# Gated cross-attention followed by shared and top-2 routed experts

A Trainium2 kernel in raw Bass, and a series of changes to it. Each change is traced through the code, then its result is given.

The kernel processes 4096 tokens as 32 tiles of 128 rows. Each engine runs its own stream through `over_tiles`, which unrolls the first and last steps and puts the middle ones in a `Fori` loop. During attention the sync engine also loads `w_all` in pieces into two `stage` slots; the scalar engine copies each piece into `w_all[0]` (`s_high`), and Pool writes the remainder into `w_all[1]` (`s_split`). The shared expert then runs over the first `NT - LATE` tiles: the vector engine writes normalised rows into eight slots and computes the routing, and Pool scatters each row to its two experts' places. The routed experts follow, then the last `LATE` shared tiles interleaved with `combine`; counting semaphores order every hand-over of a slot.

## The inputs

The reference program's inputs, by name, type and shape:

~~~text
x: float32 [64, 64, 256]
ctx_1024: float32 [64, 64, 128]
g_xattn: float32 [1]
g_ffn: float32 [1]
L0_xattn_Wq: float32 [256, 256]
L0_xattn_bq: float32 [256]
L0_xattn_Wk: float32 [128, 256]
L0_xattn_bk: float32 [256]
L0_xattn_Wv: float32 [128, 256]
L0_xattn_bv: float32 [256]
L0_xattn_Wkv_dca: float32 [128, 512]
L0_xattn_bkv_dca: float32 [512]
L0_xattn_qn_w: float32 [16]
L0_xattn_qn_b: float32 [16]
L0_xattn_kn_w: float32 [16]
L0_xattn_kn_b: float32 [16]
L0_xattn_kn_dca_w: float32 [16]
L0_xattn_kn_dca_b: float32 [16]
L0_xattn_Wo: float32 [256, 256]
L0_xattn_bo: float32 [256]
L0_ffn_gate_weight: float32 [8, 256]
L0_ffn_w_gate: float32 [8, 176, 256]
L0_ffn_w_up: float32 [8, 176, 256]
L0_ffn_w_down: float32 [8, 256, 176]
L0_ffn_sw_gate: float32 [352, 256]
L0_ffn_sw_up: float32 [352, 256]
L0_ffn_sw_down: float32 [256, 352]
~~~

## The kernel

This version passes the check below. Parts that the changes do not touch are left out, as marked.

~~~python
from contextlib import ExitStack
import concourse.bass as bass
from concourse import mybir
ALU = mybir.AluOpType
ACT = mybir.ActivationFunctionType
AX = mybir.AxisListType
F32 = mybir.dt.float32
F32R = mybir.dt.float32r
I32 = mybir.dt.int32
P = 128
def gated_cross_attention_and_moe(nc, a, out):
    T, D = a["x"].shape
    W = D + 2
    NS = 64
    NQ = T // NS
    NM, ND = 48, 16
    NK = NM + ND
    HD = 16
    H = D // HD
    NT = T // P
    DC = D // P
    G = P // 32
    LATE = 8
    NX = 8
    EARLY = 4
    NG = 8
    SCALE = float(HD) ** -0.5
    RSQRT_SEED = 0x5F3759DF
    E = a["gateT"].shape[1]
    EBITS = (E - 1).bit_length()
    F = 176
    FS = 2 * F
    NE = (2 * T + E * (P - 1)) // P
    NE += -NE % 8
    CUTS = {"sh": [(k, min(k + P, FS)) for k in range(0, FS, P)], "ex": [(k, min(k + P, F)) for k in range(0, F, P)]}
    CUTS["late"] = CUTS["sh"]
    with ExitStack() as ctx:
        def sb(name, shape, dt=F32):
            return ctx.enter_context(nc.sbuf_tensor(name, shape, dt))
        def pb(name, shape, dt=F32):
            return ctx.enter_context(nc.psum_tensor(name, shape, dt))
        def sem(name):
            return ctx.enter_context(nc.semaphore(name))
        ident = sb("ident", [P, P])
        proj = [sb(f"proj_{n}", [P, 8, D], F32R) for n in "hl"]
        WQ, WKM, WVM, WKD, WVD, WO = 0, 2, 3, 4, 5, 6
# ... lines 47 to 58 left out
        WALL = a["w_all"].shape[1]
        PIECE = 384
        NPIECE = WALL // PIECE
# ... lines 62 to 76 left out
        X = sb("X", [P, NT, D])
# ... lines 78 to 84 left out
        ARENA = 10 * 1024 + 992
        arena = sb("arena", [P, ARENA])
        used = [0]
        def take(*shape, dt=F32):
            n = 1
            for d in shape:
                n *= d
            at, used[0] = used[0], used[0] + n
            assert used[0] <= ARENA
            ap = arena[:, at:at + n]
            if dt != F32:
                ap = ap.bitcast(dt)
            names = "abcde"[:len(shape)]
            return ap.rearrange("p (" + " ".join(names) + ") -> p " + " ".join(names),
                                **dict(zip(names, shape))) if len(shape) > 1 else ap
# ... lines 100 to 103 left out
        NV = 2 * H + 1
# ... lines 105 to 113 left out
        S = take(2, G, 4, NK)
# ... lines 115 to 117 left out
        PT = take(G, DC, P)
# ... lines 119 to 142 left out
        lg = take(NT, E)
        oh1 = take(NT, E)
        oh2 = take(NT, E)
        both = take(NT, E)
        pfx = take(NT, E)
        cumA = take(NT, E)
        cumB = take(NT, E)
        cand = take(NT, E)
        r1 = take(NT)
        r2 = take(NT)
        w1 = take(NT)
        w2 = take(NT)
        wsum = take(NT)
        pos1f = take(NT)
        pos2f = take(NT)
        pos = take(NT, 2, dt=I32)
        tiles_f = take(E)
        tiles_i = take(E, dt=I32)
        endA = take(E)
        endB = take(E)
        start = take(E)
        ge_end = take(NE, E)
        te_f = take(NE)
        te8 = take(NE // 8)
        te = take(NE // 8, dt=I32)
        pS = pb("pS", [P, G, 512])
        p_sc = pS[:, :, 0:256]
        p_pt = pS[:, :, 256:512]
        pQK = pb("pQK", [P, 512])
        pV = pb("pV", [P, 512])
        p_v = pV[:, 0:D]
        p_logits = pV[:, 256:256 + NT * E]
        pT = pb("pT", [P, 2, DC, P])
        p_x = pT[:, 0].rearrange("p c n -> p (c n)")
        pCO = pb("pCO", [P, 512])
        p_c = pCO[:, 0:256].rearrange("p (c n) -> p c n", c=DC)
        p_o = pCO[:, 256:512]
        s_w, s_k = sem("weights_loaded"), sem("constants_loaded")
        s_x = [sem(f"x_loaded{n}") for n in range(4)]
        s_id = sem("identity_made")
        s_ws = [sem(f"staged{n}") for n in range(2)]
        s_high, s_split = sem("weights_high"), sem("weights_split")
        s_yz, s_yh = sem("y_zeros"), sem("y_high")
# ... lines 186 to 225 left out
        def ge(eng, s, value):
            if not isinstance(value, int) or value > 0:
                eng.wait_ge(s, value)
        def settle(eng):
            eng.sem_inc(s_passed[eng], 1)
        def over_tiles(eng, step, n=NT, unroll=2, low=0, ahead=2, behind=1):
            first = max(unroll, -(-behind // unroll) * unroll)
            rounds = max(0, (n - ahead - first) // unroll)
            for i in range(low, min(first, n + max(behind, 2))):
                step(i, i % unroll)
            if rounds:
                with eng.Fori(first // unroll, first // unroll + rounds) as r:
                    for b in range(unroll):
                        step(r * unroll + b, b)
            for i in range(first + rounds * unroll, n + max(behind, 2)):
                step(i, i % unroll)
        def over_attention(eng, step):
            over_tiles(eng, step, NT, 4, -3, 4, behind=5)
        def passes(t, b, each, ring=4):
            return (t // ring) * each if isinstance(t, int) else (t - b) * (each // ring)
        def at_tile(ap, t, width=1):
            return ap[:, t * width:(t + 1) * width] if isinstance(t, int) else ap[:, bass.ds(t * width, width)]
        def real(t, n=NT):
            return not isinstance(t, int) or 0 <= t < n
        def heads(ap):
            return ap.rearrange("p (h d) -> p h d", d=HD)
        xs = nc.dram_tensor("rows_by_expert", [NE * P, W], F32, kind="Internal").ap()
        ys = nc.dram_tensor("outputs_by_token", [2 * T + 4 * P, D], F32, kind="Internal").ap()
        def row_tile(dram, t):
            return dram[t * P:(t + 1) * P] if isinstance(t, int) else dram[bass.ts(t, P)]
        bank = [pS[:, 0, :], pS[:, 1, :], pS[:, 2, :], pS[:, 3, :], pQK[:], pV[:],
                pT[:].rearrange("p a c n -> p (a c n)"), pCO[:]]
        def gate_up(k, b):
            if k != "ex":
                return bank[2 * b][:, 0:FS], bank[2 * b + 1][:, 0:FS]
            return bank[2 * b][:, 0:F], bank[2 * b][:, F:2 * F]
        p_xT, p_hT, p_y = bank[4], bank[5], bank[6]
        def with_more(step, after):
            def more(i, b):
                step(i, b)
                for f in after.get(i, ()) if isinstance(i, int) else ():
                    f()
            return more
        def ffn_pe(pe, k, n, after={}):
            U = 8
# ... lines 271 to 276 left out
            def load_expert(t, tb):
                if tb == 0:
                    r = t // 8
                    pe.reg_load(eight, te[0:1, r:r + 1] if isinstance(t, int) else te[0:1, bass.ds(r, 1)])
                pe.reg_alu(regs[tb % 4], eight, EBITS * tb, ALU.logical_shift_right)
                pe.reg_alu(regs[tb % 4], regs[tb % 4], (1 << EBITS) - 1, ALU.bitwise_and)
            def products(dst, pairs):
                last = len(pairs) - 1
                for m, ((xh, xl), (wh, wl)) in enumerate(pairs):
                    pe.matmul(dst, xh, wl, start=(m == 0), stop=False)
                    pe.matmul(dst, xl, wh, start=False, stop=False)
                    r = pe.matmul(dst, xh, wh, start=False, stop=(m == last))
                return r
            def step(i, b):
                b2, o = b % 2, 1 - b % 2
                def transpose_x(t, tb):
                    if k != "ex":
                        pe.wait_ge(s["x"], t + 1)
                        src = x2[:, tb, :] if k == "sh" else x2_late[:, tb % 4, :]
                    else:
                        r = tb % 4
                        pe.wait_ge(s_xs[r], passes(t, r, 16) + 16)
                        src = rows_in[:, r, :]
                    ge(pe, s["xl"], t)
                    for c in range(DC):
                        m = pe.transpose(p_xT[:, c * P:(c + 1) * P], src[:, c * P:(c + 1) * P], ident[:])
                    m.then_inc(s["xt"], 1)
# ... lines 304 to 341 left out
        def ffn_act(act, k, n):
            s, cuts = ffn[k], CUTS[k]
            def high_x(t, b):
                act.wait_ge(s["xt"], t + 1)
                ge(act, s["gu"], t - 1)
                act.activation(xTs[0][:, b].rearrange("p c n -> p (c n)"), p_xT[:, 0:D], ACT.Copy).then_inc(s["xh"], 1)
            def step(i, b):
                e, o = b % 2, 1 - b % 2
                if isinstance(i, int) and i == 0:
                    high_x(0, 0)
                if real(i + 1, n):
                    high_x(i + 1, o)
                if real(i - 1, n):
                    act.wait_ge(s["ht"], i)
                    ge(act, s["y"], i - 2)
                    for m, (k0, k1) in enumerate(cuts):
                        r = act.activation(hTs[0][0:k1 - k0, o, m, :], p_hT[0:k1 - k0, m * P:(m + 1) * P], ACT.Copy)
                    r.then_inc(s["hh"], 1)
                if real(i, n):
                    act.wait_ge(s["gu"], i + 1)
                    ge(act, s["h"], i - 1)
                    act.activation(sg[:, e, 0:cuts[-1][1]], gate_up(k, e)[0], ACT.Silu).then_inc(s["silu"], 1)
                if k == "ex" and real(i - 2, n):
                    act.wait_ge(s["y"], i - 1)
                    r = (b - 2) % 4
                    ge(act, s_ys[r], passes(i - 2, r, 16))
                    act.activation(y_sb[:, r, :], p_y[:, 0:D], ACT.Copy).then_inc(s["yd"], 1)
            over_tiles(act, step, n, 4)
        def ffn_dve(dve, k, n, make_x, after={}, makes=None):
            U = NX if k == "sh" else 4
            s, cuts = ffn[k], CUTS[k]
            def rest_x(t, b):
                dve.wait_ge(s["xh"], t + 1)
                ge(dve, s["gu"], t - 1)
                dve.tensor_tensor(xTs[1][:, b].rearrange("p c n -> p (c n)"), p_xT[:, 0:D],
                                  xTs[0][:, b].rearrange("p c n -> p (c n)").bitcast(F32), ALU.subtract).then_inc(s["xl"], 1)
            def step(i, b):
                e, o = b % 2, 1 - b % 2
                if isinstance(i, int) and i == 0:
                    if make_x:
                        for t in range(3):
                            make_x(t, t)
                    rest_x(0, 0)
                if real(i + 1, n):
                    rest_x(i + 1, o)
                if real(i - 1, n):
                    dve.wait_ge(s["hh"], i)
                    ge(dve, s["y"], i - 2)
                    for m, (k0, k1) in enumerate(cuts):
                        r = dve.tensor_tensor(hTs[1][0:k1 - k0, o, m, :], p_hT[0:k1 - k0, m * P:(m + 1) * P],
                                              hTs[0][0:k1 - k0, o, m, :].bitcast(F32), ALU.subtract)
                    r.then_inc(s["hl"], 1)
                if real(i, n):
                    dve.wait_ge(s["silu"], i + 1)
                    ge(dve, s["ht"], i - 1)
                    w = cuts[-1][1]
                    dve.tensor_tensor(hid[:, e, 0:w], sg[:, e, 0:w], gate_up(k, e)[1], ALU.mult).then_inc(s["h"], 1)
                if make_x and real(i + 3, makes or n):
                    make_x(i + 3, (b + 3) % U)
                if k == "ex" and real(i, n):
                    dve.wait_ge(s_xs[b], passes(i, b, 16) + 16)
                    dve.tensor_scalar(rank_off[:, b:b + 1], rows_in[:, b, D + 1:W], at_tile(te_f, i), 1.0,
                                      ALU.not_equal, ALU.mult).then_inc(s_second, 1)
                    dve.tensor_scalar(pad_off[:, b:b + 1], rows_in[:, b, D + 1:W], -1.0, float(P * b),
                                      ALU.is_equal, ALU.mult).then_inc(s_second, 1)
                    dve.wait_ge(s_second, 2 * i + 2)
                    ge(dve, s_ys[b], passes(i, b, 16))
                    dve.scalar_tensor_tensor(out=dest[:, b, :], in0=rank_off[:, b:b + 1], scalar=rows_in[:, b, D:D + 1],
                                             in1=pad_off[:, b:b + 1], op0=ALU.add, op1=ALU.add).then_inc(s_dest, 1)
                if k != "ex" and real(i - 2, n):
                    t = i - 2 if k == "sh" else i - 2 + NT - LATE
                    dve.wait_ge(s["y"], i - 1)
                    dve.scalar_tensor_tensor(out=X[:, t, :], in0=p_y[:, 0:D], scalar=tg[:, 1:2], in1=X[:, t, :],
                                             op0=ALU.mult, op1=ALU.add).then_inc(s["yd"], 1)
            over_tiles(dve, with_more(step, after), n, U, ahead=3)
        def router(dve):
            count = [0]
            p_counts = bank[7].rearrange("p (n t e) -> p n t e", n=2, e=E)
            sums = {}
            def done(ins):
                count[0] += 1
                ins.then_inc(s_rs_, 1)
                dve.wait_ge(s_rs_, count[0])
            def over_e(v):
                return v.unsqueeze(2).broadcast_to([P, NT, E])
            def over_t(v):
                return v.unsqueeze(1).broadcast_to([P, NT, E])
            def exponents():
                dve.wait_ge(s_lg, NT)
                dve.tensor_copy(token_e1[:, :, 0], tok_idx[:])
                p_lg = p_logits.rearrange("p (t e) -> p t e", e=E)
                done(dve.tensor_reduce(r1, p_lg, AX.X, ALU.max))
                dve.tensor_tensor(lg, p_lg, over_e(r1), ALU.subtract).then_inc(s_rx, 1)
            def choose():
# ... lines 436 to 439 left out
                e1 = token_e1[:, :, 1]
                for w, oh, e in ((w1, oh1, e1), (w2, oh2, r2)):
                    done(dve.tensor_reduce(w, lg, AX.X, ALU.max))
                    done(dve.tensor_tensor(cand, lg, over_e(w), ALU.is_lt))
# ... lines 444 to 446 left out
                    if w is w1:
                        done(dve.scalar_tensor_tensor(out=lg, in0=oh, scalar=-2.0, in1=lg, op0=ALU.mult, op1=ALU.add))
                dve.tensor_tensor(both, oh1, oh2, ALU.add).then_inc(s_oh, 1)
                dve.tensor_scalar(x2_row[:, 0:EARLY, D:W], token_e1[:, 0:EARLY, :], 1.0, None, ALU.mult)
            def weights():
                done(dve.tensor_tensor(wsum, w1, w2, ALU.add))
                done(dve.tensor_scalar(wsum, wsum, 1e-20, None, ALU.add))
                done(dve.reciprocal(wsum, wsum))
                done(dve.tensor_tensor(w1, w1, wsum, ALU.mult))
                done(dve.tensor_tensor(w2, w2, wsum, ALU.mult))
            def prefix():
                dve.wait_ge(s_cnt, 1)
                done(dve.tensor_copy(cumA, p_counts[:, 1]))
                src, dst, d = cumA, cumB, 1
                while d < NT:
                    done(dve.tensor_copy(dst[:, 0:d, :], src[:, 0:d, :]))
                    done(dve.tensor_tensor(dst[:, d:NT, :], src[:, d:NT, :], src[:, 0:NT - d, :], ALU.add))
                    src, dst, d = dst, src, 2 * d
                done(dve.tensor_tensor(pfx, src, p_counts[:, 0], ALU.add))
                done(dve.tensor_tensor(pfx, pfx, p_counts[:, 1], ALU.subtract))
                sums["tiles"] = src
            def starts():
                src = sums["tiles"]
                done(dve.tensor_scalar(tiles_f, src[:, NT - 1, :], float(P - 1), None, ALU.add))
                done(dve.tensor_copy(tiles_i, tiles_f))
                done(dve.tensor_scalar(tiles_i, tiles_i, 7, None, ALU.arith_shift_right))
                done(dve.tensor_copy(tiles_f, tiles_i))
                done(dve.tensor_copy(endA, tiles_f))
                a_, b_, d = endA, endB, 1
                while d < E:
                    done(dve.tensor_copy(b_[:, 0:d], a_[:, 0:d]))
                    done(dve.tensor_tensor(b_[:, d:E], a_[:, d:E], a_[:, 0:E - d], ALU.add))
                    a_, b_, d = b_, a_, 2 * d
                done(dve.tensor_tensor(start, a_, tiles_f, ALU.subtract))
                done(dve.tensor_scalar(start, start, float(P), None, ALU.mult))
                done(dve.tensor_tensor(pfx, pfx, over_t(start), ALU.add))
                sums["ends"] = a_
            def positions():
                for oh, pf in ((oh1, pos1f), (oh2, pos2f)):
                    done(dve.tensor_tensor(cand, oh, pfx, ALU.mult))
                    done(dve.tensor_reduce(pf, cand, AX.X, ALU.add))
                dve.tensor_copy(pos[:, :, 0], pos1f)
                dve.tensor_copy(pos[:, :, 1], pos2f).then_inc(s_pos, 1)
            def tile_experts():
                dve.wait_ge(s_tri, 4 * 16)
                a_ = sums["ends"]
                done(dve.tensor_tensor(ge_end, j_idx.unsqueeze(2).broadcast_to([P, NE, E]),
                                       a_.unsqueeze(1).broadcast_to([P, NE, E]), ALU.is_ge))
                done(dve.tensor_reduce(te_f, ge_end, AX.X, ALU.add))
                done(dve.tensor_scalar(te_f, te_f, float(E - 1), None, ALU.min))
                done(dve.tensor_tensor(ge_end[:, :, 0], te_f, place_value, ALU.mult))
                done(dve.tensor_reduce(te8, ge_end[:, :, 0].rearrange("p (r m) -> p r m", m=8), AX.X, ALU.add))
                dve.tensor_copy(te, te8).then_inc(s_te, 1)
            return exponents, choose, prefix, starts, positions, weights, tile_experts
        N_W, N_K = 9 * 16, 4 * 16
        Q = NT // 4
        @block.sync
        def _(sp):
            def load_y(t, b):
                if real(t):
                    ge(sp, s_y, t - 1)
                    src = a["ctxT"][:, bass.ts(t, P)] if not isinstance(t, int) else a["ctxT"][:, t * P:(t + 1) * P]
                    sp.dma_start(y_in[:, b, :], src).then_inc(s_yl[b], 16)
            for dst, src in (
                (w_in[:, WQ:WQ + DC], a["wq"].rearrange("(c p) n -> p c n", p=P)),
                (w_in[:, WKM:WKM + 4], a["wkv"].rearrange("w p n -> p w n")),
                (rows, a["rows"]), (vecs[:], a["vecs"]), (par_mask[:], a["par_mask"]), (row_masks, a["row_masks"]),
# ... lines 514 to 528 left out
            def attention_io(i, b):
                load_y(i + 4, b % 2)
                if real(i, NPIECE):
                    ge(sp, s_split, i - 1)
                    sp.dma_start(stage[:, b % 2, :], at_tile(a["w_all"], i, PIECE)).then_inc(s_ws[b % 2], 16)
                if real(i - 2):
                    t = i - 2
# ... lines 536 to 547 left out
            def load_rows(j, b):
                if real(j, NE):
                    ge(sp, ffn["ex"]["xt"], j - 3)
                    ge(sp, s_dest, j - 3)
                    sp.dma_start(rows_in[:, b, :], row_tile(xs, j)).then_inc(s_xs[b], 16)
            def expert_io(i, b):
                load_rows(i + 3, (b + 3) % 4)
# ... lines 555 to 559 left out
            def load_outputs(t, b):
                if real(t):
                    ge(sp, s_os[b], passes(t, b, 16, NG))
                    both_ranks = ys[0:2 * T, :].rearrange("(t r) d -> t (r d)", r=2)
                    sp.dma_start(g[:, b].rearrange("p r d -> p (r d)"), row_tile(both_ranks, t)).then_inc(s_g[b], 16)
            def store_out(t, b):
                if real(t):
                    sp.wait_ge(s_cmb, t + 1)
                    sp.dma_start(row_tile(out, t), g[:, b, 1, :]).then_inc(s_os[b], 16)
            AHEAD = NG - 2
            def combine_io(i, b):
                load_outputs(i + AHEAD, (b + AHEAD) % NG)
                store_out(i, b)
# ... lines 573 to 580 left out
        def _(pool):
# ... lines 582 to 625 left out
            def normalise(t, b):
                pool.wait_ge(s_rd, t + 1)
                for n, (k0, k1) in enumerate(((0, NM), (NM, NK))):
                    p = S[:, b, :, :, k0:k1].rearrange("p g c k -> p (g c) k")
                    r = den[:, b, n, :].unsqueeze(2).broadcast_to([P, H, k1 - k0])
                    pool.tensor_tensor(p, p, r, ALU.mult).then_inc(s_nm, 1)
            def step(i, b):
                even, odd = b % 2, (b + 1) % 2
                if real(i + 3):
                    spread_y(i + 3, odd)
                if real(i + 2, NT + 5):
                    newton(i + 2, even)
                if real(i):
                    normalise(i, even)
                if real(i, NPIECE):
                    pool.wait_ge(s_high, i + 1)
                    settle(pool)
                    pool.tensor_tensor(at_tile(w_all[1], i, PIECE), stage[:, even, :],
                                       at_tile(w_all[0], i, PIECE).bitcast(F32), ALU.subtract).then_inc(s_split, 1)
            over_attention(pool, step)
            pool.wait_ge(s_zf, 16)
            pool.wait_ge(s_pos, 1)
            def places(i, b):
                pool.tensor_copy(idx[:, b, :], pos[:, i, :]).then_inc(s_idx, 1)
                return [bass.IndirectOffsetOnAxis(ap=idx[:, b, n:n + 1], axis=0) for n in range(2)]
            def scatter(i, b):
                if real(i):
                    ge(pool, s_sc1[b], passes(i, b, 32, NX))
                    settle(pool)
                    to = places(i, b)
                    pool.wait_ge(s_idx, i + 1)
                    pool.wait_ge(ffn["sh"]["x"], i + 1)
                    settle(pool)
                    for n in range(2):
                        pool.indirect_dma_start(xs, to[n], x2_row[:, b, :], None).then_inc(s_sc1[b], 16)
            over_tiles(pool, scatter, unroll=NX)
            def scatter_back(i, b):
                if real(i, NE):
                    pool.wait_ge(s_dest, i + 1)
                    pool.wait_ge(ffn["ex"]["yd"], i + 1)
                    settle(pool)
                    to = bass.IndirectOffsetOnAxis(ap=dest[:, b, 0:1], axis=0)
                    pool.indirect_dma_start(ys, to, y_sb[:, b, :], None).then_inc(s_ys[b], 16)
            over_tiles(pool, scatter_back, NE, 4)
        @block.scalar
        def _(act):
            act.wait_ge(s_w, N_W)
            act.activation(masks_r[:], row_masks, ACT.Copy)
            act.wait_ge(s_cen, 1)
            act.wait_ge(s_zero, 2)
            act.activation(rows_r[0:4, :], rows, ACT.Copy).then_inc(s_rh, 1)
            for n in range(2):
                act.activation(proj[0][:, 4 * n:4 * n + 4], w_in[:, 4 * n:4 * n + 4], ACT.Copy).then_inc(s_wh, 1)
            act.wait_ge(s_st, 1)
            act.activation(rstd1[:, 0:Q], rstd1[:, 0:Q], ACT.Sqrt).then_inc(s_rt, 1)
            def step(i, b):
                even, odd = b % 2, (b + 1) % 2
                if real(i + 2):
# ... lines 684 to 687 left out
                    ge(act, s_tq, t - 1)
                    act.activation(qk[:, even, :], pQK[:], ACT.Copy).then_inc(s_raw, 1)
                if real(i):
                    act.wait_ge(s_mx, 2 * (i + 1))
                    act.activation(S[:, even], S[:, even], ACT.Exp, scale=SCALE).then_inc(s_ex, 1)
                if real(i - 1):
                    t = i - 1
                    act.wait_ge(s_pt, t + 1)
                    ge(act, s_pv, t)
                    act.activation(PT.rearrange("p g c n -> p g (c n)"), p_pt, ACT.Copy).then_inc(s_pe, 1)
                if real(i + 1):
                    t = i + 1
                    act.wait_ge(s_tq, t + 1)
                    ge(act, s_sc, t - 1)
                    act.activation(qT[:, odd].rearrange("p c n -> p (c n)"), pT[:, 0].rearrange("p c n -> p (c n)"),
                                   ACT.Identity, scale=vecs[:, 0:1], bias=vecs[:, 1:2])
                    for par in range(2):
                        for n, (k0, k1) in enumerate(((0, NM), (NM, NK))):
                            m = act.activation(
                                kT[:, odd, :, par, :, k0:k1],
                                pT[:, 1].rearrange("p c (s k) -> p c s k", s=2)[:, :, :, k0:k1],
                                ACT.Identity, scale=kvec[:, par, 2 * n:2 * n + 1], bias=kvec[:, par, 2 * n + 1:2 * n + 2])
                    m.then_inc(s_qe, 1)
                if real(i, NPIECE):
                    n = (i - even) * 8 + 16 if not isinstance(i, int) else (i // 2 + 1) * 16
                    act.wait_ge(s_ws[even], n)
                    settle(act)
                    act.activation(at_tile(w_all[0], i, PIECE), stage[:, even, :], ACT.Copy).then_inc(s_high, 1)
                if real(i - 1):
                    t = i - 1
                    act.wait_ge(s_pv, t + 1)
                    ge(act, s_wo, t - 1)
                    act.activation(hTs[0][:, odd, 0:DC], p_c, ACT.Copy).then_inc(s_ch, 1)
                if real(i + 3) or real(i - 4):
                    if real(i - 4):
                        act.wait_ge(s_t2, i - 3)
                        if real(i + 3):
                            act.wait_ge(s_tx, i + 4)
                        ge(act, s_lg, i - 4)
                        act.activation(x2aT.rearrange("p c n -> p (c n)"), pT[:, 1].rearrange("p c n -> p (c n)"),
                                       ACT.Copy).then_inc(s_e2, 1)
                if real(i + 3):
                    t = i + 3
                    act.wait_ge(s_tx, t + 1)
                    ge(act, s_pqk, t - 1)
                    act.activation(xTs[0][:, odd].rearrange("p c n -> p (c n)"), p_x, ACT.Copy).then_inc(s_xh, 1)
                if real(i + 2):
                    t = i + 2
                    act.wait_ge(s_proj, t + 1)
                    ge(act, s_pv, t - 3)
                    pairs = p_v.rearrange("p (j h d) -> p j h d", h=2, d=HD)
                    for s in range(2):
                        for par in range(2):
                            m = act.activation(vbd[64 * par:64 * par + 64, (b + 2) % 4, s, :, par, :],
                                               pairs[64 * s:64 * s + 64, :, par, :], ACT.Copy)
                    m.then_inc(s_vev, 1)
            def attention(i, b):
                step(i, b)
                if isinstance(i, int) and i == -1:
                    act.wait_ge(s_st, 2)
                    act.activation(rstd1[:, Q:NT], rstd1[:, Q:NT], ACT.Sqrt).then_inc(s_rt, 1)
                    act.activation(tg[:], gates[:], ACT.Tanh).then_inc(s_tg, 1)
# ... lines 750 to 756 left out
        def _(pe):
            def parts(dst, pairs, bias=None):
                for m, ((xh, xl), (wh, wl)) in enumerate(pairs):
                    pe.matmul(dst, xh, wl, start=(m == 0), stop=False)
                    pe.matmul(dst, xl, wh, start=False, stop=False)
                    pe.matmul(dst, xh, wh, start=False, stop=False)
                return pe.matmul(dst, masks_r[:], rows_r[:, bias * D:(bias + 1) * D], start=False, stop=True)
            def project(t, b):
                pe.wait_ge(s_xl, t + 1)
                pe.wait_ge(s_y, t + 1)
                ge(pe, s_raw, t)
                w = lambda n: [p[:, n, :] for p in proj]
                x = [[p[:, b, c, :] for p in xTs] for c in range(DC)]
                y = [[p[:, b, n].rearrange("p s k -> p (s k)") for p in yTs] for n in range(2)]
                parts(pQK[:, 0:D], [(x[c], w(WQ + c)) for c in range(DC)], 0)
                parts(pQK[:, D:2 * D], [(y[0], w(WKM)), (y[1], w(WKD))], 1).then_inc(s_pqk, 1)
            def project_v(t, b):
                ge(pe, s_vev, t)
                y = [[p[:, b, n].rearrange("p s k -> p (s k)") for p in yTs] for n in range(2)]
                parts(p_v, [(y[n], [p[:, w, :] for p in proj]) for n, w in enumerate((WVM, WVD))], 2).then_inc(s_proj, 1)
            def step(i, b):
                even, odd = b % 2, (b + 1) % 2
                if real(i):
# ... lines 780 to 791 left out
                if real(i - 2):
                    t = i - 2
                    pe.wait_ge(s_cl, t + 1)
                    parts(p_o, [([h[:, even, c] for h in hTs], [p[:, WO + c, :] for p in proj]) for c in range(DC)],
                          3).then_inc(s_wo, 1)
                if real(i - 1):
                    t = i - 1
# ... lines 799 to 817 left out
                if real(i - 1):
# ... lines 819 to 821 left out
                    for s in range(2):
                        for c in range(DC):
                            for g in range(G):
                                m = pe.matmul(p_c[32 * g:32 * g + 32, c, 64 * s:64 * s + 64],
                                              vbd[:, (b - 1) % 4, s, G * c + g].rearrange("p h d -> p (h d)"),
                                              PT[:, g, c, 64 * s:64 * s + 64], start=True, stop=True)
                    m.then_inc(s_pv, 1)
                if real(i - 5):
                    pe.wait_ge(s_e2, i - 4)
# ... lines 831 to 856 left out
            def counts():
                pe.wait_ge(s_oh, 1)
                pe.wait_ge(s_tri, 4 * 16)
                flat = both.rearrange("p t e -> p (t e)")
                pe.matmul(bank[7][:, 0:NT * E], tri, flat, start=True, stop=True)
                pe.matmul(bank[7][:, NT * E:2 * NT * E], ones, flat, start=True, stop=True).then_inc(s_cnt, 1)
            pe.wait_ge(s_split, NPIECE)
            ffn_pe(pe, "sh", NT - LATE, after={1: [counts]})
            ffn_pe(pe, "ex", NE)
            ffn_pe(pe, "late", LATE)
        @block.vector
        def _(dve):
# ... lines 869 to 883 left out
            def ln1_stats(n):
                dve.wait_ge(s_x[n], 16)
                for t in range(n * Q, (n + 1) * Q):
                    m = dve.bn_stats(st1[:, t, :], X[:, t, :])
                m.then_inc(s_bn, 1)
                dve.wait_ge(s_bn, n + 1)
                for t in range(n * Q, (n + 1) * Q):
                    m = dve.bn_aggr(mv1[:, t, :], st1[:, t, :])
                m.then_inc(s_mv, 1)
            def ln1_var(k0, k1):
                dve.tensor_scalar(rstd1[:, k0:k1], mv1[:, k0:k1, 1], 1e-5, None, ALU.add).then_inc(s_st, 1)
# ... lines 895 to 907 left out
            def norm_x(t, b):
                ge(dve, s_tx, t - 1)
                dve.tensor_scalar(xn[:, b, :], X[:, t, :], mv1[:, t, 0:1], at_tile(rstd1, t),
                                  ALU.subtract, ALU.mult).then_inc(s_xn, 1)
            def variances(t, b):
# ... lines 913 to 927 left out
                dve.tensor_scalar(seed[:, b, :], seed[:, b, :], -0.5, float(RSQRT_SEED), ALU.mult, ALU.add).then_inc(s_var, 1)
            def step(i, b):
                even, odd = b % 2, (b + 1) % 2
                if real(i):
# ... lines 932 to 934 left out
                    for n, (k0, k1) in enumerate(((0, NM), (NM, NK))):
                        dve.tensor_reduce(mx[:, even, n], sc[:, :, :, k0:k1], AX.X, ALU.max).then_inc(s_max, 1)
                    for n, (k0, k1) in enumerate(((0, NM), (NM, NK))):
                        dve.wait_ge(s_max, 2 * i + 1 + n)
# ... lines 939 to 941 left out
                if real(i + 1):
# ... lines 943 to 945 left out
                    dve.tensor_tensor(heads(qk[:, odd, :]), heads(qk[:, odd, :]),
                                      ya[:, odd, 0:2 * H].unsqueeze(2).broadcast_to([P, 2 * H, HD]), ALU.mult).then_inc(s_qk, 1)
                if real(i - 2):
                    t = i - 2
                    dve.wait_ge(s_wo, t + 1)
                    ge(dve, s_xw[b % 2], passes(t, b % 2, 16, 2))
                    dve.scalar_tensor_tensor(out=xm[:, even, :], in0=p_o, scalar=tg[:, 0:1], in1=X[:, t, :],
# ... lines 953 to 965 left out
                if real(i):
# ... lines 967 to 971 left out
                    dve.wait_ge(s_sum, 2 * (i + 1))
                    dve.reciprocal(den[:, even], den[:, even]).then_inc(s_rd, 1)
                if real(i + 4):
                    norm_x(i + 4, even)
                if real(i - 2):
                    t = i - 2
                    dve.wait_ge(s_res, t + 1)
                    dve.bn_stats(st2[:, even, :], xm[:, even, :]).then_inc(s_b2, 1)
                if real(i - 1) or real(i - 2):
                    if real(i - 2):
                        dve.wait_ge(s_b2, i - 1)
                    if real(i - 1):
                        dve.wait_ge(s_ch, i)
                        dve.tensor_tensor(hTs[1][:, odd, 0:DC], p_c, hTs[0][:, odd, 0:DC].bitcast(F32),
                                          ALU.subtract).then_inc(s_cl, 1)
                    if real(i - 2):
                        dve.bn_aggr(mvr[:, even, :], st2[:, even, :]).then_inc(s_mvr, 1)
                if real(i + 3):
                    dve.wait_ge(s_xh, i + 4)
                    dve.tensor_tensor(xTs[1][:, odd].rearrange("p c n -> p (c n)"), p_x,
                                      xTs[0][:, odd].rearrange("p c n -> p (c n)").bitcast(F32), ALU.subtract).then_inc(s_xl, 1)
                if real(i - 3):
                    dve.wait_ge(s_mvr, i - 2)
                    dve.tensor_scalar(mv2[:, i - 3, :], mvr[:, odd, :], 1.0, None, ALU.mult).then_inc(s_l2, 1)
            dve.memset(var, 1.0).then_inc(s_v1, 1)
            dve.wait_ge(s_v1, 1)
            norm_x(0, 0)
            def attention(i, b):
                step(i, b)
                if isinstance(i, int) and i < 0:
                    ln1_stats(i + 4)
                if isinstance(i, int) and i == -1:
                    dve.wait_ge(s_mv, 4)
                    ln1_var(Q, NT)
                if isinstance(i, int) and i == 0:
                    dve.wait_ge(s_rt, 2)
                    dve.reciprocal(rstd1[:, Q:NT], rstd1[:, Q:NT]).then_inc(s_r1, 1)
                    dve.wait_ge(s_r1, 2)
                    dve.wait_ge(s_tg, 1)
            over_attention(dve, attention)
            dve.wait_ge(s_k, N_K)
            def norm_2(i, b, x2=x2):
                return dve.tensor_scalar(x2[:, b, :], X[:, i, :], mv2[:, i, 0:1],
                                         rstd2[:, i:i + 1] if isinstance(i, int) else rstd2[:, bass.ds(i, 1)],
                                         ALU.subtract, ALU.mult)
            def x2_again(i, b):
                ge(dve, ffn["sh"]["xt"], i - NX + 1)
                ge(dve, s_sc1[b], passes(i, b, 32, NX))
                m = norm_2(i, b)
                if not isinstance(i, int) or i >= EARLY:
                    m = dve.tensor_scalar(x2_row[:, b, D:W], token_e1[:, i, :], 1.0, None, ALU.mult)
                m.then_inc(ffn["sh"]["x"], 1)
            exponents, choose, prefix, starts, positions, weights, tile_experts = router(dve)
            exponents()
            ffn_dve(dve, "sh", NT - LATE, x2_again, makes=NT,
                    after={0: [choose], 1: [prefix], 2: [starts], 3: [positions], 4: [weights], 6: [tile_experts]})
            for i in range(NT - LATE + 5, NT):
                x2_again(i, i % NX)
            ffn_dve(dve, "ex", NE, None)
            dve.tensor_scalar(w1, w1, tg[:, 1:2], None, ALU.mult).then_inc(s_o1, 1)
            dve.tensor_scalar(w2, w2, tg[:, 1:2], None, ALU.mult).then_inc(s_o1, 1)
            dve.wait_ge(s_o1, 2)
            def combine(i, b):
                if real(i):
                    dve.wait_ge(s_g[b], passes(i, b, 16, NG) + 16)
                    dve.scalar_tensor_tensor(out=g[:, b, 0, :], in0=g[:, b, 0, :], scalar=at_tile(w1, i), in1=X[:, i, :],
                                             op0=ALU.mult, op1=ALU.add).then_inc(s_o1, 1)
                    dve.wait_ge(s_o1, i + 3)
                    dve.scalar_tensor_tensor(out=g[:, b, 1, :], in0=g[:, b, 1, :], scalar=at_tile(w2, i), in1=g[:, b, 0, :],
                                             op0=ALU.mult, op1=ALU.add).then_inc(s_cmb, 1)
            def x2_of_late(t, b):
                ge(dve, ffn["late"]["xt"], t - 3)
                norm_2(t + NT - LATE, b, x2_late).then_inc(ffn["late"]["x"], 1)
            each = (NT - LATE) // LATE
            ffn_dve(dve, "late", LATE, x2_of_late,
                    after={n: [lambda t=t: combine(t, t % NG) for t in range(n * each, (n + 1) * each)] for n in range(LATE)})
            for t in range(NT - LATE, NT):
                combine(t, t % NG)
def layout(np, i):
    f = lambda n: np.asarray(i[n])
    T, D = 4096, 256
    HD = 16
# ... lines 1054 to 1068 left out
    vec = [np.tile(f("L0_xattn_" + n), 8) for n in ("qn_w", "qn_b", "kn_w", "kn_b", "kn_dca_w", "kn_dca_b")]
    par = (np.arange(128) // HD % 2)
    def lay(w):
        k = w.shape[0]
        w = np.concatenate([w, np.zeros((-k % 128,) + w.shape[1:], w.dtype)])
        return np.ascontiguousarray(w.reshape(-1, 128, *w.shape[1:]).swapaxes(0, 1)).reshape(128, -1)
# ... lines 1075 to 1079 left out
    return {
# ... lines 1081 to 1089 left out
        "e_idx": np.tile(np.arange(8, dtype=np.float32), (128, 1)),
        "place_value": np.tile(8.0 ** (np.arange(72) % 8), (128, 1)).astype(np.float32),
        "tok_idx": 2 * np.arange(T, dtype=np.float32).reshape(32, 128).T,
        "pad": np.stack([2 * T - 1 + np.arange(128), np.full(128, -1)], axis=1).astype(np.float32),
        "j_idx": np.tile(np.arange(72, dtype=np.float32), (128, 1)),
    }
def kernel(**inputs):
# ... lines 1097 to 1101 left out
    for name, array in layout(_np, inputs).items():
        array = _np.ascontiguousarray(array)
        arrays[f"in_{name}_dram"] = array
        aps[name] = nc.dram_tensor(f"in_{name}_dram", array.shape, mybir.dt.from_np(array.dtype), kind="ExternalInput").ap()
    out = nc.dram_tensor("out_dram", (4096, 256), F32, kind="ExternalOutput").ap()
# ... lines 1107 to 1110 left out
~~~

## The check

Each version is built for the chip and then run in the instruction-level simulator with its race detector on. The run must end, and the outputs must be finite and agree with the reference within bounds. A version can fail by a data race (a PSUM bank conflict among them), a semaphore race, a deadlock, NaN or inf, wrong values, a read of memory that it has not written, or a refusal by the build. The simulator fills memory that was never written with NaN and refuses most reads of bytes that still belong to an earlier tile.

## Change 1, to the kernel above

~~~diff
--- before.py
+++ after.py
@@ -22,6 +22,7 @@
     G = P // 32
     LATE = 8
     NX = 8
+    AHEAD_X = 5
     EARLY = 4
     NG = 8
     SCALE = float(HD) ** -0.5
@@ -369,7 +370,10 @@
             over_tiles(act, step, n, 4)
         def ffn_dve(dve, k, n, make_x, after={}, makes=None):
             U = NX if k == "sh" else 4
+            A = AHEAD_X if k == "sh" else 3
             s, cuts = ffn[k], CUTS[k]
+            def goal(i):
+                return min(i + A, max(i + 3, 2 * i - 1)) if i >= 0 else 2
             def rest_x(t, b):
                 dve.wait_ge(s["xh"], t + 1)
                 ge(dve, s["gu"], t - 1)
@@ -396,8 +400,10 @@
                     ge(dve, s["ht"], i - 1)
                     w = cuts[-1][1]
                     dve.tensor_tensor(hid[:, e, 0:w], sg[:, e, 0:w], gate_up(k, e)[1], ALU.mult).then_inc(s["h"], 1)
-                if make_x and real(i + 3, makes or n):
-                    make_x(i + 3, (b + 3) % U)
+                if make_x:
+                    for t in range(goal(i - 1) + 1, goal(i) + 1) if isinstance(i, int) else (i + A,):
+                        if real(t, makes or n):
+                            make_x(t, (b + A) % U if not isinstance(t, int) else t % U)
                 if k == "ex" and real(i, n):
                     dve.wait_ge(s_xs[b], passes(i, b, 16) + 16)
                     dve.tensor_scalar(rank_off[:, b:b + 1], rows_in[:, b, D + 1:W], at_tile(te_f, i), 1.0,
@@ -413,7 +419,7 @@
                     dve.wait_ge(s["y"], i - 1)
                     dve.scalar_tensor_tensor(out=X[:, t, :], in0=p_y[:, 0:D], scalar=tg[:, 1:2], in1=X[:, t, :],
                                              op0=ALU.mult, op1=ALU.add).then_inc(s["yd"], 1)
-            over_tiles(dve, with_more(step, after), n, U, ahead=3)
+            over_tiles(dve, with_more(step, after), n, U, ahead=A)
         def router(dve):
             count = [0]
             p_counts = bank[7].rearrange("p (n t e) -> p n t e", n=2, e=E)
@@ -708,16 +714,16 @@
                                 pT[:, 1].rearrange("p c (s k) -> p c s k", s=2)[:, :, :, k0:k1],
                                 ACT.Identity, scale=kvec[:, par, 2 * n:2 * n + 1], bias=kvec[:, par, 2 * n + 1:2 * n + 2])
                     m.then_inc(s_qe, 1)
+                if real(i - 1):
+                    t = i - 1
+                    act.wait_ge(s_pv, t + 1)
+                    ge(act, s_wo, t - 1)
+                    act.activation(hTs[0][:, odd, 0:DC], p_c, ACT.Copy).then_inc(s_ch, 1)
                 if real(i, NPIECE):
                     n = (i - even) * 8 + 16 if not isinstance(i, int) else (i // 2 + 1) * 16
                     act.wait_ge(s_ws[even], n)
                     settle(act)
                     act.activation(at_tile(w_all[0], i, PIECE), stage[:, even, :], ACT.Copy).then_inc(s_high, 1)
-                if real(i - 1):
-                    t = i - 1
-                    act.wait_ge(s_pv, t + 1)
-                    ge(act, s_wo, t - 1)
-                    act.activation(hTs[0][:, odd, 0:DC], p_c, ACT.Copy).then_inc(s_ch, 1)
                 if real(i + 3) or real(i - 4):
                     if real(i - 4):
                         act.wait_ge(s_t2, i - 3)
~~~

The shared-expert `ffn_dve` now makes `x2` tiles up to `AHEAD_X = 5` ahead, paced by `goal`, and the scalar engine copies `p_c` before its `w_all` piece. Two things are to be checked: whether `ffn_dve` and the loop over `range(NT - LATE + 5, NT)` together make each tile exactly once, and whether each `x2_again` wait on `s_sc1` can be met at the longer lead.

With `LATE = 8` the shared pass has n = 24, and `over_tiles` runs steps 0 to 7, one `Fori` round for 8 to 15, then 16 to 25. Tiles 0 to 2 are made up front, `goal` brings steps 0 to 7 up to tile 12, the `Fori` steps make 13 to 20, and steps 16 to 25 make 21 to `goal(25)` = 30. The loop over `range(NT - LATE + 5, NT)` starts at 29, so tiles 29 and 30 are made twice.

For tile 29, in slot 5, `passes(i, b, 32, NX)` gives 96: the scatters of tiles 5, 13 and 21. That count can be met. But the first making raised `ffn["sh"]["x"]` to 30 and freed the scatter of tile 29, whose two DMAs read the slot and carry `s_sc1[5]` to 128. The second making waits only for 96 and writes under them, a data race.

Those rewritten bytes are equal, since this pass changes only `X` tiles 0 to 23. The later fault would harm a chip: the repeat lifts the count to 32 and frees the scatter of tile 31 before tile 31 is written.

Verdict: it fails with a data race.

Result: the version failed with a data race.

~~~text
RaceCondition: Single-core race (core 0)
WRITE(arena) without proper synchronization with prior op READ(arena) that updates rows_scattered5 to 128, but this WRITE only waited on rows_scattered5 >= 96. The prior op is SDMA packets on SWDGE queue 0 (qPoolDynamic) engines 0,1,2,3,4,5,6,7,8,9,10,11,12,13,14,15 (#59 on engine 0).
Prior Instruction I-1901 :  PL DMACopy out=[dt.float32@rows_by_expert_set:[[258, 9216], [1, 258]]] in=[dt.float32@arena_set+3722:[[11232, 128], [1, 258]], dt.uint32@idx_set+11:[[16, 128], [1, 1]], R[Pool_last_index_1899]] queue=qPoolDynamic mode=Copy oob_is_err=True cce_op=AluOpType.bypass single_packet=False ant_dge_precooked=False  update:S[rows_scattered5]+=16
[cut]
~~~

## Change 2, to the kernel above

~~~diff
--- before.py
+++ after.py
@@ -155,7 +155,8 @@
         wsum = take(NT)
         pos1f = take(NT)
         pos2f = take(NT)
-        pos = take(NT, 2, dt=I32)
+        pos1 = take(NT, dt=I32)
+        pos2 = take(NT, dt=I32)
         tiles_f = take(E)
         tiles_i = take(E, dt=I32)
         endA = take(E)
@@ -482,11 +483,13 @@
                 done(dve.tensor_tensor(pfx, pfx, over_t(start), ALU.add))
                 sums["ends"] = a_
             def positions():
-                for oh, pf in ((oh1, pos1f), (oh2, pos2f)):
+                for oh, pf, pos in ((oh1, pos1f, pos1), (oh2, pos2f, pos2)):
                     done(dve.tensor_tensor(cand, oh, pfx, ALU.mult))
                     done(dve.tensor_reduce(pf, cand, AX.X, ALU.add))
-                dve.tensor_copy(pos[:, :, 0], pos1f)
-                dve.tensor_copy(pos[:, :, 1], pos2f).then_inc(s_pos, 1)
+                    if pf is pos1f:
+                        done(dve.tensor_copy(pos, pf))
+                    else:
+                        dve.tensor_copy(pos, pf).then_inc(s_pos, 1)
             def tile_experts():
                 dve.wait_ge(s_tri, 4 * 16)
                 a_ = sums["ends"]
@@ -646,7 +649,9 @@
             pool.wait_ge(s_zf, 16)
             pool.wait_ge(s_pos, 1)
             def places(i, b):
-                pool.tensor_copy(idx[:, b, :], pos[:, i, :]).then_inc(s_idx, 1)
+                for n, pos in enumerate((pos1, pos2)):
+                    m = pool.tensor_copy(idx[:, b, n:n + 1], pos[:, i:i + 1] if isinstance(i, int) else pos[:, bass.ds(i, 1)])
+                m.then_inc(s_idx, 1)
                 return [bass.IndirectOffsetOnAxis(ap=idx[:, b, n:n + 1], axis=0) for n in range(2)]
             def scatter(i, b):
                 if real(i):
@@ -708,16 +713,16 @@
                                 pT[:, 1].rearrange("p c (s k) -> p c s k", s=2)[:, :, :, k0:k1],
                                 ACT.Identity, scale=kvec[:, par, 2 * n:2 * n + 1], bias=kvec[:, par, 2 * n + 1:2 * n + 2])
                     m.then_inc(s_qe, 1)
+                if real(i - 1):
+                    t = i - 1
+                    act.wait_ge(s_pv, t + 1)
+                    ge(act, s_wo, t - 1)
+                    act.activation(hTs[0][:, odd, 0:DC], p_c, ACT.Copy).then_inc(s_ch, 1)
                 if real(i, NPIECE):
                     n = (i - even) * 8 + 16 if not isinstance(i, int) else (i // 2 + 1) * 16
                     act.wait_ge(s_ws[even], n)
                     settle(act)
                     act.activation(at_tile(w_all[0], i, PIECE), stage[:, even, :], ACT.Copy).then_inc(s_high, 1)
-                if real(i - 1):
-                    t = i - 1
-                    act.wait_ge(s_pv, t + 1)
-                    ge(act, s_wo, t - 1)
-                    act.activation(hTs[0][:, odd, 0:DC], p_c, ACT.Copy).then_inc(s_ch, 1)
                 if real(i + 3) or real(i - 4):
                     if real(i - 4):
                         act.wait_ge(s_t2, i - 3)
~~~

The positions are kept in two tensors, `pos1` and `pos2`, which `places` copies into `idx` with two instructions, and the scalar engine copies `p_c` before its `w_all` piece. Two things are to be checked: whether `s_idx` at `i + 1` means that both columns of `idx` are written, and whether the earlier wait on `s_pv` can always be met before that step's `s_high` increment.

`positions` waits through `done` on each reduce and on the copy into `pos1`; the copy into `pos2` then raises `s_pos`, so that count covers both tensors. In `places` the first `pool.tensor_copy` writes column 0 of `idx[:, b]`, the second writes column 1, and only the second raises `s_idx`, once per tile. The Trainium skill's "GPSIMD Engine Reference" states that a core starts an instruction after finishing its share of the one before, and that completion needs all eight cores. `s_idx` at `i + 1` therefore covers both columns.

At scalar step i the moved wait asks `s_pv` for i, that is tile i - 1. Its matmuls read `PT`, copied earlier in the same scalar step, and `vbd`, copied in step i - 3. The rows behind `PT` are scaled by `normalise` in Pool step i - 1, and the `s_high` counts that let Pool reach it come from scalar steps before i. Piece i is needed by Pool's split at the end of its step i, and through `ge(sp, s_split, i - 1)` by the load of piece i + 2. Neither feeds tile i - 1, so no circle forms. The block's `s_wo` wait asks for i - 2, an increment that precedes this `s_pv` in PE's stream.

Verdict: it passes the check.

Result: the version passed the check.

## Change 3, to the kernel above

~~~diff
--- before.py
+++ after.py
@@ -20,8 +20,9 @@
     NT = T // P
     DC = D // P
     G = P // 32
-    LATE = 8
+    LATE = 4
     NX = 8
+    AHEAD_X = 5
     EARLY = 4
     NG = 8
     SCALE = float(HD) ** -0.5
@@ -369,7 +370,10 @@
             over_tiles(act, step, n, 4)
         def ffn_dve(dve, k, n, make_x, after={}, makes=None):
             U = NX if k == "sh" else 4
+            A = AHEAD_X if k == "sh" else 3
             s, cuts = ffn[k], CUTS[k]
+            def goal(i):
+                return min(i + A, max(i + 3, 2 * i - 1)) if i >= 0 else 2
             def rest_x(t, b):
                 dve.wait_ge(s["xh"], t + 1)
                 ge(dve, s["gu"], t - 1)
@@ -396,8 +400,10 @@
                     ge(dve, s["ht"], i - 1)
                     w = cuts[-1][1]
                     dve.tensor_tensor(hid[:, e, 0:w], sg[:, e, 0:w], gate_up(k, e)[1], ALU.mult).then_inc(s["h"], 1)
-                if make_x and real(i + 3, makes or n):
-                    make_x(i + 3, (b + 3) % U)
+                if make_x:
+                    for t in range(goal(i - 1) + 1, goal(i) + 1) if isinstance(i, int) else (i + A,):
+                        if real(t, makes or n):
+                            make_x(t, (b + A) % U if not isinstance(t, int) else t % U)
                 if k == "ex" and real(i, n):
                     dve.wait_ge(s_xs[b], passes(i, b, 16) + 16)
                     dve.tensor_scalar(rank_off[:, b:b + 1], rows_in[:, b, D + 1:W], at_tile(te_f, i), 1.0,
@@ -413,7 +419,7 @@
                     dve.wait_ge(s["y"], i - 1)
                     dve.scalar_tensor_tensor(out=X[:, t, :], in0=p_y[:, 0:D], scalar=tg[:, 1:2], in1=X[:, t, :],
                                              op0=ALU.mult, op1=ALU.add).then_inc(s["yd"], 1)
-            over_tiles(dve, with_more(step, after), n, U, ahead=3)
+            over_tiles(dve, with_more(step, after), n, U, ahead=A)
         def router(dve):
             count = [0]
             p_counts = bank[7].rearrange("p (n t e) -> p n t e", n=2, e=E)
@@ -708,16 +714,16 @@
                                 pT[:, 1].rearrange("p c (s k) -> p c s k", s=2)[:, :, :, k0:k1],
                                 ACT.Identity, scale=kvec[:, par, 2 * n:2 * n + 1], bias=kvec[:, par, 2 * n + 1:2 * n + 2])
                     m.then_inc(s_qe, 1)
+                if real(i - 1):
+                    t = i - 1
+                    act.wait_ge(s_pv, t + 1)
+                    ge(act, s_wo, t - 1)
+                    act.activation(hTs[0][:, odd, 0:DC], p_c, ACT.Copy).then_inc(s_ch, 1)
                 if real(i, NPIECE):
                     n = (i - even) * 8 + 16 if not isinstance(i, int) else (i // 2 + 1) * 16
                     act.wait_ge(s_ws[even], n)
                     settle(act)
                     act.activation(at_tile(w_all[0], i, PIECE), stage[:, even, :], ACT.Copy).then_inc(s_high, 1)
-                if real(i - 1):
-                    t = i - 1
-                    act.wait_ge(s_pv, t + 1)
-                    ge(act, s_wo, t - 1)
-                    act.activation(hTs[0][:, odd, 0:DC], p_c, ACT.Copy).then_inc(s_ch, 1)
                 if real(i + 3) or real(i - 4):
                     if real(i - 4):
                         act.wait_ge(s_t2, i - 3)
~~~

`LATE` becomes 4, the shared-expert `ffn_dve` makes `x2` tiles up to `AHEAD_X = 5` ahead, paced by `goal`, and the scalar engine copies `p_c` before its `w_all` piece. Two things are to be checked: whether `ffn_dve` and the loop over `range(NT - LATE + 5, NT)` make each tile exactly once, and whether each `x2_again` wait on `s_sc1` can be met at the longer lead.

With `LATE = 4` the shared pass has n = 28. `over_tiles` runs steps 0 to 7, then (28 - 5 - 8) // 8 = 1 `Fori` round for 8 to 15, then 16 to 29. Tiles 0 to 2 are made up front. `goal` over steps 0 to 7 is 3, 4, 5, 6, 7, 9, 11, 12, and each step makes `goal(i - 1) + 1` to `goal(i)`, so 3 to 12 come once. The `Fori` steps make 13 to 20. Step 16 starts at 21, step 26 makes 31, and `real(t, makes or n)` with `makes` 32 stops the rest. The trailing range starts at 33 and is empty. `each` is 28 // 4 = 7, so `after` combines tiles 0 to 27 and the final loop 28 to 31.

Tile t waits on `s_sc1` for the scatter of tile t - 8. The first is tile 8, at step 5, after `positions` has raised `s_pos` behind step 3. That scatter needs `ffn["sh"]["x"]` at t - 7, a count the vector engine gave earlier, so Pool waits for nothing still ahead in the vector stream. The wait on `xt` asks for at most i - 2, and `rest_x(i + 1)` in the same step already waited for `xh` at i + 2, which follows `xt` at i + 2.

Verdict: it passes the check.

Result: the version passed the check.

## Change 4, on top of change 3

~~~diff
--- before.py
+++ after.py
@@ -22,7 +22,7 @@
     G = P // 32
     LATE = 4
     NX = 8
-    AHEAD_X = 5
+    AHEAD_X = 6
     EARLY = 4
     NG = 8
     SCALE = float(HD) ** -0.5
@@ -383,7 +383,7 @@
                 e, o = b % 2, 1 - b % 2
                 if isinstance(i, int) and i == 0:
                     if make_x:
-                        for t in range(3):
+                        for t in range(A):
                             make_x(t, t)
                     rest_x(0, 0)
                 if real(i + 1, n):
@@ -1031,7 +1031,7 @@
             exponents()
             ffn_dve(dve, "sh", NT - LATE, x2_again, makes=NT,
                     after={0: [choose], 1: [prefix], 2: [starts], 3: [positions], 4: [weights], 6: [tile_experts]})
-            for i in range(NT - LATE + 5, NT):
+            for i in range(NT - LATE + 2 + AHEAD_X, NT):
                 x2_again(i, i % NX)
             ffn_dve(dve, "ex", NE, None)
             dve.tensor_scalar(w1, w1, tg[:, 1:2], None, ALU.mult).then_inc(s_o1, 1)
~~~

`AHEAD_X` becomes 6, the first step of `ffn_dve` makes `A` tiles instead of three, and the trailing `x2_again` loop starts at `NT - LATE + 2 + AHEAD_X`. Two things are to be checked: whether the tiles made up front and those that `goal` schedules are disjoint, and whether `choose` has written `token_e1` before any `x2_again` reads it for a tile from `EARLY` on.

`for t in range(A)` now makes tiles 0 to 5 up front, while `goal(-1)` is still 2. Step 0 therefore makes tile 3, step 1 tile 4, step 2 tile 5 and step 3 tile 6: tiles 3, 4 and 5 are made twice, and each making raises `ffn["sh"]["x"]`. The count is 6 up front and 10 after step 3, with only tiles 0 to 6 written. The trailing range starts at 36 and is empty.

`choose` follows step 0, but tiles 4 and 5 satisfy `i >= EARLY` and read `token_e1` up front, before it. That order is wrong too. Steps 1 and 2 make both tiles again after `choose` and before any scatter, so those early values do not reach `xs`.

Pool's scatters start when `positions`, after step 3, raises `s_pos`. The scatter of tile 7 waits for the count at 8, which step 1 already gave. Tile 7 is first written in step 4, behind `positions` in the vector stream. No semaphore orders that write before the scatter's read of slot 7 of `x2_row`, so the DMA can send rows not yet written: a data race.

Verdict: it fails with a data race.

Result: the version failed with a data race.

~~~text
RaceCondition: Single-core race (core 0)
READ(arena) without proper synchronization with prior op WRITE(arena) which is DVE instruction #898, but this READ is only synchronized with DVE instructions through #892. The current op is SDMA packets on SWDGE queue 0 (qPoolDynamic) engines 0,1,2,3,4,5,6,7,8,9,10,11,12,13,14,15 (#14 on engine 0).
Prior Instruction I-8397 : DVE TensorScalarPtr out=[dt.float32@arena_set+4238:[[11232, 128], [1, 256]]] in=[dt.float32@X_set+1792:[[8192, 128], [1, 256]], dt.float32@mv2_set+14:[[64, 128], [1, 1]], dt.float32@rstd2_set+7:[[32, 128], [1, 1]]] op0=AluOpType.subtract reverse0=False op1=AluOpType.mult reverse1=False apply_transpose=False is_tensor_scalar_addr=False is_scalar_tensor_tensor=False is_tensor_tensor_scan=False negate_second_output=False 
[cut]
~~~

## Change 5, on top of change 3

~~~diff
--- before.py
+++ after.py
@@ -20,7 +20,7 @@
     NT = T // P
     DC = D // P
     G = P // 32
-    LATE = 4
+    LATE = 8
     NX = 8
     AHEAD_X = 5
     EARLY = 4
@@ -419,7 +419,7 @@
                     dve.wait_ge(s["y"], i - 1)
                     dve.scalar_tensor_tensor(out=X[:, t, :], in0=p_y[:, 0:D], scalar=tg[:, 1:2], in1=X[:, t, :],
                                              op0=ALU.mult, op1=ALU.add).then_inc(s["yd"], 1)
-            over_tiles(dve, with_more(step, after), n, U, ahead=A)
+            over_tiles(dve, with_more(step, after), n, U, ahead=3)
         def router(dve):
             count = [0]
             p_counts = bank[7].rearrange("p (n t e) -> p n t e", n=2, e=E)
@@ -1031,7 +1031,7 @@
             exponents()
             ffn_dve(dve, "sh", NT - LATE, x2_again, makes=NT,
                     after={0: [choose], 1: [prefix], 2: [starts], 3: [positions], 4: [weights], 6: [tile_experts]})
-            for i in range(NT - LATE + 5, NT):
+            for i in range(NT - LATE + 2 + AHEAD_X, NT):
                 x2_again(i, i % NX)
             ffn_dve(dve, "ex", NE, None)
             dve.tensor_scalar(w1, w1, tg[:, 1:2], None, ALU.mult).then_inc(s_o1, 1)
~~~

`LATE` becomes 8, `ffn_dve` passes `ahead=3` to `over_tiles` while still making tiles `A` ahead, and the trailing `x2_again` loop starts at `NT - LATE + 2 + AHEAD_X`. Two things are to be checked: whether that loop starts at the first tile that `ffn_dve` has not made, and whether every `i + A` reached in the `Fori` rounds is a tile below `makes`.

With `LATE = 8` the shared pass has n = 24, and `ahead=3` gives (24 - 3 - 8) // 8 = 1 round: steps 0 to 7, `Fori` steps 8 to 15, then 16 to 25. Tiles 0 to 2 are made up front, `goal` takes steps 0 to 7 through tile 12, the `Fori` steps make 13 to 20, and steps 16 to 25 make 21 to `goal(25)` = 30. The trailing loop starts at 24 + 2 + 5 = 31 and makes tile 31 alone. Its waits are `xt` at 24, equal to the tiles this pass transposes, and `s_sc1[7]` at 96 for tiles 7, 15 and 23. Each tile raises `ffn["sh"]["x"]` once, so Pool's `i + 1` names the right tile.

`real` is true for any register index, so with such an index the bound must come from the trip count. In the `Fori` steps i is at most 15, so `i + A` is at most 20, below `makes` = 32, and `rest_x(i + 1)` reaches 16, below 24. The slot `(b + A) % U` equals the tile modulo 8, and `passes` then yields 32 per turn of the ring, one turn's two DMAs.

Verdict: it passes the check.

Result: the version passed the check.
